# A change to a kernel

A Trainium2 kernel in raw Bass for eight cores. Each change is traced through the code before it is run; then its result is given, and at the end why.

## The inputs

The reference program's inputs, by name, type and shape, before any split over the cores:

~~~text
x: float32 [32, 64, 256]
ctx_2048: float32 [32, 64, 256]
itok_BxS_0_1023: int32 [32, 64]
g_xattn: float32 [4]
g_ffn: float32 [4]
L0_xattn_ln_w: float32 [256]
L0_xattn_ln_b: float32 [256]
L0_xattn_wq: float32 [2048, 256]
L0_xattn_wq_scale: float32 []
L0_xattn_q_in_scale: float32 [256]
L0_xattn_wqx: float32 [2048, 256]
L0_xattn_wqx_scale: float32 []
L0_xattn_qx_in_scale: float32 [256]
L0_xattn_wk: float32 [1024, 256]
L0_xattn_wk_scale: float32 []
L0_xattn_k_in_scale: float32 [256]
L0_xattn_wv: float32 [1024, 256]
L0_xattn_wv_scale: float32 []
L0_xattn_v_in_scale: float32 [256]
L0_xattn_w_kv_x: float32 [2048, 256]
L0_xattn_qln_w: float32 [128]
L0_xattn_qln_b: float32 [128]
L0_xattn_kln_w: float32 [128]
L0_xattn_kln_b: float32 [128]
L0_xattn_qxln_w: float32 [128]
L0_xattn_qxln_b: float32 [128]
L0_xattn_kxln_w: float32 [128]
L0_xattn_kxln_b: float32 [128]
L0_xattn_wproj: float32 [256, 4096]
L0_xattn_proj_w_scale: float32 []
L0_xattn_proj_in_scale: float32 []
L0_xattn_proj_smooth: float32 [4096]
L0_ffn_gate_w: float32 [32, 256]
L0_ffn_wg: float32 [32, 256, 176]
L0_ffn_wu: float32 [32, 256, 176]
L0_ffn_wd: float32 [32, 176, 256]
L0_ffn_swg: float32 [256, 352]
L0_ffn_swu: float32 [256, 352]
L0_ffn_swd: float32 [352, 256]
L1_xattn_q_w: float32 [256, 256]
L1_xattn_q_b: float32 [256]
L1_xattn_k_w: float32 [256, 256]
L1_xattn_k_b: float32 [256]
L1_xattn_v_w: float32 [256, 256]
L1_xattn_v_b: float32 [256]
L1_xattn_k_img_w: float32 [256, 256]
L1_xattn_k_img_b: float32 [256]
L1_xattn_v_img_w: float32 [256, 256]
L1_xattn_v_img_b: float32 [256]
L1_xattn_o_w: float32 [256, 256]
L1_xattn_o_b: float32 [256]
L1_xattn_norm_q_w: float32 [256]
L1_xattn_norm_k_w: float32 [256]
L1_xattn_norm_k_img_w: float32 [256]
L1_ffn_W_up: float32 [1024, 256]
L1_ffn_W_gate: float32 [1024, 256]
L1_ffn_W_down: float32 [256, 1024]
L2_xattn_Wq: float32 [256, 256]
L2_xattn_bq: float32 [256]
L2_xattn_Wkv: float32 [256, 512]
L2_xattn_bkv: float32 [512]
L2_xattn_Wp: float32 [256, 256]
L2_xattn_bp: float32 [256]
L2_ffn_gate_w: float32 [1024, 256]
L2_ffn_gate_b: float32 [1024]
L2_ffn_val_w: float32 [1024, 256]
L2_ffn_val_b: float32 [1024]
L2_ffn_out_w: float32 [256, 1024]
L2_ffn_out_b: float32 [256]
L3_xattn_W_kvc: float32 [256, 64]
L3_xattn_W_dq: float32 [256, 96]
L3_xattn_W_uq: float32 [96, 2048]
L3_xattn_W_qr: float32 [96, 1024]
L3_xattn_W_uk: float32 [64, 2048]
L3_xattn_W_kr: float32 [64, 64]
L3_xattn_W_uv: float32 [64, 2048]
L3_xattn_W_o: float32 [2048, 256]
L3_ffn_w_gate: float32 [1024, 256]
L3_ffn_w_up: float32 [1024, 256]
L3_ffn_w_down: float32 [256, 1024]
~~~

## The kernel

This version passes the check below. Parts that the changes do not touch are left out, as marked.

~~~python
import numpy as np
from contextlib import ExitStack
import concourse.bass as bass
from concourse import mybir
F32 = mybir.dt.float32
BF16 = mybir.dt.bfloat16
F32R = mybir.dt.float32r
I32 = mybir.dt.int32
F8 = mybir.dt.float8e4
I16 = mybir.dt.int16
F16 = mybir.dt.float16
U16 = mybir.dt.uint16
# ... lines 13 to 15 left out
P = 128
CORES = 8
B_ALL, S, D = 32, 64, 256
B = B_ALL // CORES
T = B * S
NT = T // P
T_KEYS = B_ALL * S
NT_KEYS = T_KEYS // P
KD = D // P
BPT = P // S
# ... lines 26 to 28 left out
class Stage:
# ... lines 30 to 37 left out
    def sb(self, name, shape, dt=F32):
        return self.ctx.enter_context(self.nc.sbuf_tensor(f"{self.name}_{name}", shape, dt))
    def ps(self, name, shape, dt=F32):
        return self.ctx.enter_context(self.nc.psum_tensor(f"{self.name}_{name}", shape, dt))
# ... lines 42 to 58 left out
class Steps:
    def __init__(self, eng, sem, first=0):
        self.eng, self.sem, self.first, self.count = eng, sem, first, 0
    def __call__(self, ins):
        self.count += 1
        ins.then_inc(self.sem, 1)
        self.eng.wait_ge(self.sem, self.first + self.count)
# ... lines 66 to 80 left out
ROPE = 64
# ... lines 82 to 105 left out
class RowNorm:
# ... lines 107 to 111 left out
    def count(self, nc, dve, src):
# ... lines 113 to 133 left out
L0_SCALAR_ORDER = (("turned", 1), ("copy_probs", 0), ("normals", 2, 0), ("exp", 1), ("normals", 2, 1), ("scale_out", 0), ("high", 2))
L0_VECTOR_ORDER = (("count", 2, 0), ("quantise", -1, 0), ("shifts", 2, 0), ("quantise", -1, 1), ("count", 2, 1), ("soft", 1), ("shifts", 2, 1), ("norm_probs", 1), ("low", 1))
def l0_xattn(nc, a, env):
    HD = P
    NG, BLOCKS = a["l0_w"].shape[0], a["l0_w"].shape[3]
    HP = (BLOCKS - 4) // 2
    SCALE = float(1.0 / np.sqrt(HD))
# ... lines 141 to 146 left out
    with ExitStack() as hold:
        sb = lambda name, shape, dt=F32: hold.enter_context(nc.sbuf_tensor(f"l0x_{name}", shape, dt))
        keys_home = env.KT[:].rearrange("p j t -> p (j t)").bitcast(F32)
# ... lines 150 to 161 left out
        with Stage(nc, "l0x") as st:
# ... lines 163 to 184 left out
            ps = st.ps("ps", [P, 8, 512])
            ps_ab = ps[:, 0:2, :].rearrange("p a (j c) -> p a j c", c=P)
            ps_n = ps[:, 2:4, :].rearrange("p b c -> p (b c)").rearrange("p (j c) -> p j c", c=P)
            ps_s = ps[:, 4, 0:2 * BPT * S].rearrange("p (a b t) -> p a b t", a=2, b=BPT)
            ps_p = ps[:, 5, 0:2 * P].rearrange("p (a c) -> p a c", a=2)
            ps_o = ps[:, 5:5 + BPT, 2 * P:2 * P + 2 * HP * S].rearrange("p b (c s) -> p b c s", s=S)
# ... lines 191 to 198 left out
            with st.block() as block:
# ... lines 200 to 218 left out
                def _(pool):
# ... lines 220 to 225 left out
                    nc.gpsimd.tensor_copy(env.identb[:], ident[:]).then_inc(ident_made, 1)
# ... lines 227 to 235 left out
                def _(pe):
# ... lines 237 to 262 left out
                    def score(m):
                        pe.wait_ge(g("qk_copied"), m + 1)
                        pe.wait_ge(g("soft_step"), 2 * m)
                        for att in range(2):
                            for b in range(BPT):
                                ins = mm(ps_s[:, att, b, :], qT[:, att, b].rearrange("p h s -> p (h s)"), kT[:, att, b * S:(b + 1) * S], start=True, stop=True)
# ... lines 269 to 275 left out
                    def mix(m):
                        pe.wait_ge(g("p_copied"), m + 1)
                        for att in range(2):
                            for b in range(BPT):
                                rows = slice(b * S, (b + 1) * S)
                                ins = mm(ps_o[:, b, att * HP:(att + 1) * HP, :], value[rows, m % VALUES, att, :], pT[rows, att, :], start=True, stop=True)
# ... lines 282 to 298 left out
                def _(act):
# ... lines 300 to 310 left out
                    def turned(m):
# ... lines 312 to 326 left out
                    def scale_out(m):
                        act.wait_ge(g("o_made"), m + 1)
                        act.wait_ge(g("cat_made"), m)
                        for c in range(2 * HP):
                            ins = nc.scalar.activation(y[:, c, :].rearrange("p (b s) -> p b s", s=S), ps_o[:, :, c, :], ACT.Copy,
# ... lines 332 to 340 left out
                    for part in range(env.PARTS):
                        at = slice(part * env.E, (part + 1) * env.E)
                        nc.scalar.copy(own_expert[at, :], env.identb[at, at]).then_inc(expert_made, 1)
                    act.wait_ge(expert_made, env.PARTS)
                    nc.scalar.copy(env.expert_of[:].rearrange("e (x c) -> e x c", x=env.E),
                                   own_expert[:].unsqueeze(2).to_broadcast([env.PARTS * env.E, env.E, env.expert_of.shape[1] // env.E]))
# ... lines 347 to 364 left out
                    in_turn({"normals": normals, "turned": turned, "exp": exp, "copy_probs": copy_probs, "scale_out": scale_out, "high": high}, L0_SCALAR_ORDER, UNITS)
                @block.vector
                def _(dve):
                    tt, ts = nc.vector.tensor_tensor, nc.vector.tensor_scalar
                    def count(m, att):
# ... lines 370 to 384 left out
                    def soft(m):
# ... lines 386 to 388 left out
                        link(nc.vector.tensor_reduce(top[:], flat(ps_s), AX.X, ALU.max))
                        link(tt(flat(scores[:]), flat(ps_s), top[:].unsqueeze(2).to_broadcast([P, 2 * BPT, S]), ALU.subtract))
# ... lines 391 to 416 left out
                    first.count(nc, dve, X)
# ... lines 418 to 420 left out
                    second.count(nc, dve, h)
# ... lines 422 to 435 left out
                    in_turn({"count": count, "shifts": shifts, "soft": soft, "norm_probs": norm_probs, "quantise": quantise, "low": low}, L0_VECTOR_ORDER, UNITS)
# ... lines 437 to 444 left out
def mx_exponents(nc, link, x, work, shared):
    low = shared[:, 0, 0:x.shape[1] // MX_BLOCK]
# ... lines 447 to 456 left out
def mx_back(nc, clipped, least, out):
    split = lambda v: v.rearrange("p (b i) -> p b i", i=MX_BLOCK)
    blocks = clipped.shape[1] // MX_BLOCK
    return nc.vector.tensor_tensor(split(out), split(clipped), least[:, 0:blocks].unsqueeze(2).to_broadcast([P, blocks, MX_BLOCK]), ALU.mult)
def mx_scale(nc, link, x, eighth, clipped, shared, least, largest):
    blocks = x.shape[1] // MX_BLOCK
# ... lines 463 to 493 left out
class Ahead:
    def __init__(self, nc, a, env, sb):
        self.nc, self.a, self.env = nc, a, env
# ... lines 497 to 507 left out
        names = ("k_loaded", "cleared", "l1f_loaded", "l2f_loaded0", "l2f_loaded1", "l2f_loaded2", "mx_loaded0", "mx_loaded1", "summed", "totalled", "gamma_step",
                 "scaled", "ternary0", "ternary1", "ternary2", "ternary3", "ternary4", "ternary5", "whole", "v_made", "v_copied", "v_step", "v_shifted", "v_clipped", "v_rounded",
                 "k_made", "k_read", "k_step", "parts_made", "mx_step", "mx_made", "turned", "copied")
        self.sem = {name: env.sem(f"ahead_{name}") for name in names}
    def banks(self, st):
        self.ps, self.ps_t = st.ps("ps_ahead", [P, DEPTH, V_CHUNK]), st.ps("ps_turn", [P, 8, P], BF16)
# ... lines 514 to 517 left out
    def load(self, sp):
        a, g, env = self.a, self.sem, self.env
        H = a["l1f_downT"].shape[0]
# ... lines 521 to 525 left out
    def load_mx(self, sp, j):
        w = self.a[("L3_ffn_w_gate", "L3_ffn_w_up")[j]]
        sp.dma_start(self.stage[:, self.MX_PLACE[j], :].rearrange("p (r c) -> p r c", c=w.shape[1]), w.rearrange("(r p) c -> p r c", p=P)).then_inc(self.sem[f"mx_loaded{j}"], 16)
    def load_l2f(self, sp, j):
        w = self.a[("l2f_gateT", "l2f_valT", "l2f_outT")[j]]
        sp.dma_start(self.stage[:, self.L2F_PLACE[j], :].rearrange("p (r c) -> p r c", c=w.shape[1]), w.rearrange("(r p) c -> p r c", p=P)).then_inc(self.sem[f"l2f_loaded{j}"], 16)
# ... lines 532 to 583 left out
    def turn(self, pe, kind, i):
# ... lines 585 to 595 left out
        for j in range(8):
            ins = self.nc.tensor.transpose(self.ps_t[:, j, :], src[j], self.env.identb[:])
        ins.then_inc(g["turned"], 1)
# ... lines 599 to 625 left out
    def whole_values(self, act, o, half):
        act.wait_ge(self.sem["v_clipped"], o + 1)
        if o > 0:
            act.wait_ge(self.sem["turned"], TURN["v", 1] + 1)
        self.nc.scalar.activation(self.rounded[:, half * MX_WIDE:(half + 1) * MX_WIDE], self.half_values(o, half), ACT.Identity,
                                  bias=self.shifts[:, 1:2]).then_inc(self.sem["v_rounded"], 1)
    def ternary(self, i):
        env, j = self.env, i
        H = env.l1f_up.shape[2] // 2
# ... lines 635 to 640 left out
    def round_ternary(self, act, j, step, half):
        g = self.sem
        _, w, out = self.ternary(j)
        rows = slice(half * w.shape[1] // 2, (half + 1) * w.shape[1] // 2)
# ... lines 645 to 655 left out
    def magnitude(self, act, j, step):
        g = self.sem
        _, w, _ = self.ternary(j)
        act.wait_ge(g["l1f_loaded"] if j < 3 else g[f"l2f_loaded{j - 3}"], 48 if j < 3 else 16)
        each, width = SUM_PIECES // w.shape[1], w.shape[1] * w.shape[2] // SUM_PIECES
# ... lines 661 to 665 left out
    def copy(self, act, kind, i):
        env = self.env
        act.wait_ge(self.sem["turned"], TURN[kind, i] + 1)
# ... lines 669 to 671 left out
        elif kind == "k":
            dst, src = env.KT[:, :, i * P:(i + 1) * P], self.ps_t[:]
# ... lines 674 to 690 left out
    def scale(self, dve, i):
        g, env = self.sem, self.env
# ... lines 693 to 696 left out
        count = self.env.l1f_down.shape[1] * P * D
        add, floor = (1e-8, 0.0) if i == 0 else (0.0, 1e-5)
        link = Steps(dve, g["gamma_step"], 2 * i)
        link(self.nc.vector.tensor_scalar(gamma, self.ps[:, 1, 0:last - first], 1.0 / count, add, ALU.mult, ALU.add))
# ... lines 701 to 718 left out
    def round_keys(self, dve, u, part):
# ... lines 720 to 739 left out
        elif part == 2:
# ... lines 741 to 743 left out
            else:
                dve.wait_ge(g["turned"], TURN["k", NT * u - 1] + 1)
# ... lines 746 to 752 left out
    def round_mx(self, dve, i, part):
# ... lines 754 to 773 left out
        else:
            if i > 0:
                dve.wait_ge(g["turned"], TURN["mx", i - 1] + 1)
            nc.vector.tensor_tensor(split(self.mx[:]), split(x), least, ALU.max).then_inc(g["mx_made"], 1)
def l0_ffn(nc, a, env):
    E = a["l0f_gateT"].shape[1]
    TOTAL = a["l0f_down"].shape[0]
    ROUTED = TOTAL - a["L0_ffn_swd"].shape[0]
# ... lines 782 to 788 left out
    PARTS, SLOT = 3, E
    rows = [min(P, TOTAL - b * P) for b in range(NB)]
    X, HT, ident, identb = env.X, env.HT, env.ident, env.identb
    with ExitStack() as hold:
        sb = lambda name, shape, dt=F32: hold.enter_context(nc.sbuf_tensor(f"l0f_{name}", shape, dt))
# ... lines 794 to 808 left out
        with Stage(nc, "l0f_route") as st:
            norm = RowNorm(st, "norm")
            h = env.KT[:].rearrange("p j t -> p (j t)").bitcast(F32)[:, 0:NT * D].rearrange("p (n d) -> p n d", d=D)
# ... lines 812 to 818 left out
            names = ("h_made", "x_turned", "x_copied", "l_made", "step", "exp_made", "found", "one_made", "parts_made", "turned", "copied")
            h_made, x_turned, x_copied, l_made, step, exp_made, found, one_made, parts_made, turned, copied = (st.sem(s) for s in names)
            wide = lambda v: v.unsqueeze(2).to_broadcast([P, NT, E])
            with st.block(clears=False) as block:
# ... lines 823 to 833 left out
                def _(pe):
# ... lines 835 to 852 left out
                    for n in range(NT):
                        ins = nc.tensor.transpose(ps_t[:, n, :], parts[:, n].rearrange("p a e -> p (a e)"), identb[:])
                    ins.then_inc(turned, 1)
                @block.scalar
                def _(act):
# ... lines 858 to 867 left out
                    act.wait_ge(turned, 1)
# ... lines 869 to 871 left out
                def _(dve):
                    tt, ts, link = nc.vector.tensor_tensor, nc.vector.tensor_scalar, Steps(dve, step)
                    norm.count(nc, dve, X)
# ... lines 875 to 981 left out
def l1_xattn(nc, a, env):
    NH = 16
    HD = D // NH
    HH = NH // KD
    EPS = 1e-6
    SCALE = 1.0 / np.sqrt(HD)
    X, ident, CT = env.X, env.ident, env.CT
    Q, K = range(2)
    env.down_x, env.down_loaded = env.ctx.enter_context(nc.sbuf_tensor("down_x", [P, 2, MX_WIDE], F32)), env.sem("down_loaded")
    c_twice = env.c_twice = env.ctx.enter_context(nc.sbuf_tensor("c_twice", [P, KD, NT * BPT, 2, S], F32))
    with Stage(nc, "l1x") as st:
# ... lines 993 to 1002 left out
        PAIRS, WITH_SUMS = NH // 2, 2 * HD + 2
# ... lines 1004 to 1007 left out
        ps = st.ps("ps", [P, 8, 512])
# ... lines 1009 to 1014 left out
        ps_s = [ps[:, 5 + k, :].rearrange("p (h t) -> p h t", t=S) for k in range(KD)]
        ps_p = [[blocks(ps[:, 3 + k, :]) for k in range(KD)], [blocks(bank_t), blocks(bank_k)]]
        ps_o = [bank[:, 0:PAIRS * WITH_SUMS].rearrange("p (j c) -> p j c", c=WITH_SUMS) for bank in (bank_o, bank_q)]
# ... lines 1018 to 1031 left out
        with st.block() as block:
# ... lines 1033 to 1043 left out
            def _(pool):
# ... lines 1045 to 1047 left out
                nc.gpsimd.affine_select(out=head_mask[:], in_=head_mask[:], compare_op=ALU.is_ge, fill=0.0, base=0,
                                        pattern=[[-HD, HH]], channel_multiplier=1).then_inc(g("masked"), 1)
                pool.wait_ge(g("masked"), 1)
                nc.gpsimd.affine_select(out=head_mask[:], in_=head_mask[:], compare_op=ALU.is_ge, fill=0.0, base=HD - 1,
                                        pattern=[[HD, HH]], channel_multiplier=-1).then_inc(g("masked"), 1)
# ... lines 1053 to 1057 left out
                for odd in range(2):
                    nc.gpsimd.memset(values[odd * S:(odd + 1) * S, :, :, 2 * HD + odd:2 * HD + odd + 1], 1.0).then_inc(g("ones_made"), 1)
# ... lines 1060 to 1068 left out
            def _(pe):
# ... lines 1070 to 1086 left out
                def score(n):
                    pe.wait_ge(g(f"keys_made{n}"), BPT)
                    pe.wait_ge(g("q_copied"), n + 1)
                    for k in range(KD):
                        if n > 0:
                            pe.wait_ge(g("scores_moved"), (n - 1) * KD + k + 1)
                        for b in range(BPT):
                            ins = mm(ps_s[k][b * S:(b + 1) * S], qkT[:, Q, n, k, b * S:(b + 1) * S], keys[:, n, b, k], start=True, stop=True)
# ... lines 1095 to 1104 left out
                def mix(n, k):
                    pe.wait_ge(g("p_copied"), n * KD + k + 1)
                    pe.wait_ge(g("ones_made"), 2)
                    for j in range(HH // 2):
                        pair = k * HH // 2 + j
                        for b in range(BPT):
                            ins = mm(ps_o[n][b * S:(b + 1) * S, pair, :], probsT[:, n, k, j, b * S:(b + 1) * S], values[:, n * BPT + b, pair, :], start=True, stop=True)
# ... lines 1112 to 1187 left out
            def _(dve):
# ... lines 1189 to 1204 left out
                def spread_values(n):
# ... lines 1206 to 1209 left out
                    for odd in range(2):
                        rows, cols = slice(odd * S, (odd + 1) * S), slice(odd * HD, (odd + 1) * HD)
                        ins = tt(values[rows, mine, :, cols], ps_v[rows, mine, :].rearrange("p b (j c) -> p b j c", c=2 * HD)[:, :, :, cols],
                                 b_v[rows, :].rearrange("p (j c) -> p j c", c=2 * HD)[:, :, cols].unsqueeze(1).to_broadcast([S, BPT, PAIRS, HD]), ALU.add)
                    ins.then_inc(g("values_made"), 1)
                def soft(n, k):
                    i = n * KD + k
                    dve.wait_ge(g("scores_made"), i + 1)
                    nc.vector.tensor_reduce(top[:, n, k, :], ps_s[k], AX.X, ALU.max).then_inc(g("found"), 1)
                    dve.wait_ge(g("found"), i + 1)
                    tt(scores[:, n, k], ps_s[k], top[:, n, k, :].unsqueeze(2).to_broadcast([P, HH, S]), ALU.subtract).then_inc(g("scores_moved"), 1)
                def scale_out(n):
                    dve.wait_ge(g("o_made"), n + 1)
                    nc.vector.reciprocal(inv[:, n], ps_o[n][:, :, 2 * HD:WITH_SUMS]).then_inc(g("inverted"), 1)
                    dve.wait_ge(g("inverted"), n + 1)
                    by_head = lambda v: v.rearrange("p j (e d) -> p j e d", d=HD)
                    tt(by_head(o[:, n, :].rearrange("p (j c) -> p j c", c=2 * HD)), by_head(ps_o[n][:, :, 0:2 * HD]),
                       inv[:, n].unsqueeze(3).to_broadcast([P, PAIRS, 2, HD]), ALU.mult).then_inc(g("o_scaled"), 1)
# ... lines 1228 to 1232 left out
                row_norm.count(nc, dve, X)
# ... lines 1234 to 1257 left out
def l2_ffn(nc, a, env):
    H = a["l2f_outT"].shape[0]
    HK = H // P
    HALF, HKH = H // 2, HK // 2
    X, identb = env.X, env.identb
    upT, downT, gamma = env.l2f_up, env.l2f_down, env.l2f_gamma
    with Stage(nc, "l2f") as st:
# ... lines 1265 to 1290 left out
        with st.block(clears=False) as block:
# ... lines 1292 to 1303 left out
            def _(dve):
# ... lines 1305 to 1332 left out
                row_norm.count(nc, dve, X)
# ... lines 1334 to 1373 left out
            def _(pe):
                def turn(n):
                    pe.wait_ge(xq_made, n + 1)
                    for k in range(KD):
                        ins = nc.tensor.transpose(ps_x[:, n, k, :], xq[:, n, k * P:(k + 1) * P], identb[:])
# ... lines 1379 to 1392 left out
                def turn_half(n, half):
# ... lines 1394 to 1396 left out
                    for k in range(HKH):
                        at = (half * HKH + k) * P
                        ins = nc.tensor.transpose(ps_i[:, half, k, :], iq[:, n, at:at + P], identb[:])
# ... lines 1400 to 1443 left out
class LowRank:
    LOADS = 7
    def __init__(self, nc, a, env):
        self.nc, self.a = nc, a
        self.ctx = env.ctx.enter_context(ExitStack())
        sb = lambda name, shape, dt=F32: self.ctx.enter_context(nc.sbuf_tensor(f"l3x_{name}", shape, dt))
        self.QC, self.KVC, self.HD, self.NH = a["L3_xattn_W_dq"].shape[1], a["L3_xattn_W_kvc"].shape[1], 128, a["l3x_uq"].shape[1]
# ... lines 1451 to 1454 left out
        raw = lambda name, width: self.ctx.enter_context(nc.sbuf_tensor(f"l3x_{name}", [self.HD, self.NH, width], F32))
# ... lines 1456 to 1487 left out
class DownMx:
    LINKS = (2, 2, 1, 1, 1, 0)
    PIECES = 2
    def __init__(self, nc, a, env, st):
        self.nc, self.a, self.env = nc, a, env
        self.x, self.loaded = env.down_x, env.down_loaded
        self.work, self.shared = st.sb("mx_work", [P, MX_WIDE]), st.sb("mx_shared", [P, 3, MX_WIDE // MX_BLOCK])
        self.out, self.ps = st.sb("mx_out", [P, self.PIECES, MX_WIDE], BF16), st.ps("mx_ps", [P, MX_WIDE // P, P], BF16)
        self.step, self.made, self.turned, self.copied = (st.sem(f"mx_{s}") for s in ("step", "made", "turned", "copied"))
# ... lines 1497 to 1519 left out
    def tensor(self, pe, i):
# ... lines 1521 to 1523 left out
        for j in range(MX_WIDE // P):
            ins = self.nc.tensor.transpose(self.ps[:, j, :], self.out[:, i, j * P:(j + 1) * P], self.env.identb[:])
        ins.then_inc(self.turned, 1)
    def scalar(self, act, i):
        act.wait_ge(self.turned, i + 1)
# ... lines 1529 to 1531 left out
def l1_ffn(nc, a, env):
    H = a["l1f_downT"].shape[0]
    HK = H // P
    X, ident = env.X, env.ident
    upT, downT, gamma = env.l1f_up, env.l1f_down, env.l1f_gamma
    low = env.low_rank = LowRank(nc, a, env)
    with Stage(nc, "l1f") as st:
        row_norm = RowNorm(st, "norm")
        xh, xT = st.sb("xh", [P, NT, D]), st.sb("xT", [P, KD, T])
        act_up, hidden = st.sb("act_up", [P, DEPTH, T]), st.sb("hidden", [P, DEPTH, T])
        out_scale = st.sb("out_scale", [P, 1])
        mx = DownMx(nc, a, env, st)
        BANK = 512
        ps_up, ps_gate, ps_y = (st.ps(s, [P, DEPTH, BANK]) for s in ("ps_up", "ps_gate", "ps_y"))
        ps_x = st.ps("ps_x", [P, NT, KD, P])
        names = ("scale_made", "xh_made", "x_turned", "x_copied", "up_made", "gate_made", "silu_made", "hidden_made", "down_made", "added")
        scale_made, xh_made, x_turned, x_copied, up_made, gate_made, silu_made, hidden_made, down_made, added = (st.sem(s) for s in names)
        with st.block(clears=False) as block:
            @block.sync
            def _(sp):
                low.load(sp)
            @block.gpsimd
            def _(pool):
                row_norm.power(nc, env, pool)
                st.clear_used()
            @block.tensor
            def _(pe):
                def down(b):
                    pe.wait_ge(hidden_made, b + 1)
                    for n in range(NT):
                        ins = nc.tensor.matmul(ps_y[:, n, 0:D], hidden[:, b % DEPTH, n * P:(n + 1) * P], downT[:, b, :], start=(b == 0), stop=(b == HK - 1))
                    ins.then_inc(down_made, 1)
                pe.wait_ge(xh_made, NT)
                for n in range(NT):
                    for k in range(KD):
                        ins = nc.tensor.transpose(ps_x[:, n, k, :], xh[:, n, k * P:(k + 1) * P], ident[:])
                ins.then_inc(x_turned, 1)
                pe.wait_ge(x_copied, 1)
                for b in range(HK):
                    for first, ps, read, done in ((0, ps_up, silu_made, up_made), (H, ps_gate, hidden_made, gate_made)):
                        if b >= DEPTH:
                            pe.wait_ge(read, b - DEPTH + 1)
                        for k in range(KD):
                            ins = nc.tensor.matmul(ps[:, b % DEPTH, 0:T], upT[:, k, first + b * P:first + (b + 1) * P], xT[:, k, :], start=(k == 0), stop=(k == KD - 1))
                        ins.then_inc(done, 1)
                    if b in MX_TURNS_AT:
                        mx.tensor(pe, MX_TURNS_AT.index(b))
                    if b > 0:
                        down(b - 1)
                down(HK - 1)
            @block.scalar
            def _(act):
                act.wait_ge(x_turned, 1)
                nc.scalar.copy(xT[:].rearrange("p k (n t) -> p n k t", t=P), ps_x[:]).then_inc(x_copied, 1)
                for b in range(HK):
                    act.wait_ge(up_made, b + 1)
                    if b >= DEPTH:
                        act.wait_ge(hidden_made, b - DEPTH + 1)
                    nc.scalar.activation(act_up[:, b % DEPTH, :], ps_up[:, b % DEPTH, 0:T], ACT.Silu, scale=gamma[:, 0:1]).then_inc(silu_made, 1)
                    if b in MX_TURNS_AT:
                        mx.scalar(act, MX_TURNS_AT.index(b))
                act.wait_ge(mx.copied, mx.PIECES)
            @block.vector
            def _(dve):
                row_norm.count(nc, dve, X)
                for n in range(NT):
                    row_norm.apply(nc, dve, xh[:, n, :], X, n).then_inc(xh_made, 1)
                nc.vector.tensor_tensor(out_scale[:], gamma[:, 2:3], env.gates[:, 5:6], ALU.mult).then_inc(scale_made, 1)
                for part in MX_PARTS_AT[-1]:
                    mx.vector(dve, *part)
                for b in range(HK):
                    dve.wait_ge(silu_made, b + 1)
                    dve.wait_ge(gate_made, b + 1)
                    if b >= DEPTH:
                        dve.wait_ge(down_made, b - DEPTH + 1)
                    nc.vector.scalar_tensor_tensor(out=hidden[:, b % DEPTH, :], in0=ps_gate[:, b % DEPTH, 0:T], scalar=gamma[:, 1:2], in1=act_up[:, b % DEPTH, :],
                                                   op0=ALU.mult, op1=ALU.mult).then_inc(hidden_made, 1)
                    for part in MX_PARTS_AT.get(b, ()):
                        mx.vector(dve, *part)
                dve.wait_ge(scale_made, 1)
# ... lines 1612 to 1617 stand in the diff
F16_STEP = 2.0 ** -24
L2_BANKS, L2_BANK, L2_PIECES = 7, 512, 3
def score_pieces(units):
    last, all_pieces = [0] * L2_BANKS, []
    for m in range(units):
        at = m * (T_KEYS // L2_BANK) % L2_BANKS
        long_first = at == L2_BANKS - 2
        widths = (2, 1, 1) if long_first else (1, 2, 1)
        firsts = (0, 2, 3) if long_first else (2, 0, 3)
        for k, (width, first) in enumerate(zip(widths, firsts)):
            banks = [(at + b) % L2_BANKS for b in range(width)]
            assert banks == list(range(banks[0], banks[0] + width))
            all_pieces.append((first * L2_BANK, width * L2_BANK, banks[0], max(last[b] for b in banks)))
            for b in banks:
                last[b] = L2_PIECES * m + k + 1
            at += width
    return all_pieces
def l2_xattn(nc, a, env):
    NH, HD, PARTS = L2_HEADS, L2_HEAD, L2_PARTS
    ROWS = PARTS * HD
    QSCALE = float(1.0 / np.sqrt(HD))
    X, ident, identb = env.X, env.ident, env.identb
    with ExitStack() as hold:
        sb = lambda name, shape, dt=F32: hold.enter_context(nc.sbuf_tensor(f"l2x_{name}", shape, dt))
        PAIR, BASE = 2, L2_BASE
        NB2 = NH // PAIR
        QT, KT, V, v_scale = sb("QT", [P, NB2, T], BF16), env.KT, env.V, env.v_scale
        q_scale, minus_q_scale = sb("q_scale", [P, NT, NH]), sb("minus_q_scale", [P, NT, NH])
        w_p = sb("w_p", [P, KD, D])
        p_bias = sb("p_bias", [P, D])
        with Stage(nc, "l2x_queries") as st:
            norm = RowNorm(st, "norm")
            w_q, bias = st.sb("w_q", [P, KD, D]), st.sb("bias", [P, D])
            xh, xT = st.sb("xh", [P, NT, D]), st.sb("xT", [P, KD, T])
            qk, scale, inv = st.sb("qk", [P, NT, D]), st.sb("scale", [P, NT, NH]), st.sb("inv", [P, NT, NH])
            parts_wide = st.sb("parts", [P, NT, NH, BASE], BF16)
            parts = parts_wide[:, :, :, 0:ROWS].rearrange("p n h (a d) -> p (n h) a d", d=HD)
            low, FEW = env.low_rank, 5
            ps_w = st.ps("ps_w", [P, low.PLACES, 512])
            ps_x, ps_q = st.ps("ps_x", [P, NT, KD, P]), st.ps("ps_q", [P, NT, D])
            ps_t = st.ps("ps_t", [P, NT, NB2, P], BF16)
            names = ("cleared", "loaded", "xh_made", "x_turned", "x_copied", "projected", "step", "parts_made", "turned", "copied")
            cleared, loaded, xh_made, x_turned, x_copied, projected, step, parts_made, turned, copied = (st.sem(s) for s in names)
            with st.block(clears=False) as block:
                @block.sync
                def _(sp):
                    sp.dma_start(w_q[:], a["L2_xattn_Wq"].rearrange("(k p) o -> p k o", p=P)).then_inc(loaded, 16)
                    sp.dma_start(bias[:], a["L2_xattn_bq"].partition_broadcast(P)).then_inc(loaded, 16)
                    sp.dma_start(w_p[:], a["L2_xattn_Wp"].rearrange("(k p) o -> p k o", p=P)).then_inc(loaded, 16)
                    sp.dma_start(p_bias[:], a["L2_xattn_bp"].partition_broadcast(P)).then_inc(loaded, 16)
                @block.gpsimd
                def _(pool):
                    norm.power(nc, env, pool)
                    pool.wait_ge(x_turned, 1)
                    nc.gpsimd.memset(parts_wide[:], 0.0).then_inc(cleared, 1)
                    st.clear_used()
                @block.tensor
                def _(pe):
                    low.multiply(pe, ps_w, range(FEW))
                    pe.wait_ge(xh_made, NT)
                    for t in range(NT):
                        for k in range(KD):
                            ins = nc.tensor.transpose(ps_x[:, t, k, :], xh[:, t, k * P:(k + 1) * P], ident[:])
                    ins.then_inc(x_turned, 1)
                    pe.wait_ge(loaded, 64)
                    pe.wait_ge(x_copied, 1)
                    for t in range(NT):
                        for k in range(KD):
                            ins = nc.tensor.matmul(ps_q[:, t, :], xT[:, k, t * P:(t + 1) * P], w_q[:, k, :], start=(k == 0), stop=(k == KD - 1))
                    ins.then_inc(projected, 1)
                    low.multiply(pe, ps_w, range(FEW, low.NH))
                    pe.wait_ge(parts_made, 1)
                    for t in range(NT):
                        for j in range(NB2):
                            ins = nc.tensor.transpose(ps_t[:, t, j, :], parts_wide[:, t, PAIR * j:PAIR * (j + 1), :].rearrange("p h r -> p (h r)"), identb[:])
                        ins.then_inc(turned, 1)
                @block.scalar
                def _(act):
                    low.copy(act, ps_w, range(FEW))
                    act.wait_ge(x_turned, 1)
                    nc.scalar.copy(xT[:].rearrange("p k (n t) -> p n k t", t=P), ps_x[:]).then_inc(x_copied, 1)
                    low.copy(act, ps_w, range(FEW, low.NH))
                    act.wait_ge(low.copied, low.NH)
                    for t in range(NT):
                        act.wait_ge(turned, t + 1)
                        nc.scalar.copy(QT[:, :, t * P:(t + 1) * P], ps_t[:, t]).then_inc(copied, 1)
                @block.vector
                def _(dve):
                    tt, ts = nc.vector.tensor_tensor, nc.vector.tensor_scalar
                    link = Steps(dve, step)
                    heads = qk[:].rearrange("p n (h d) -> p (n h) d", d=HD)
                    flat = lambda v: v[:].rearrange("p n h -> p (n h)")
                    wide = lambda v: flat(v).unsqueeze(2).to_broadcast([P, NT * NH, HD])
                    norm.count(nc, dve, X)
                    for n in range(NT):
                        norm.apply(nc, dve, xh[:, n, :], X, n).then_inc(xh_made, 1)
                    dve.wait_ge(projected, 1)
                    link(tt(qk[:], ps_q[:], bias[:].unsqueeze(1).to_broadcast([P, NT, D]), ALU.add))
                    link(ts(qk[:], qk[:], QSCALE, None, ALU.mult))
                    link(nc.vector.tensor_reduce(flat(scale), heads, AX.X, ALU.max, apply_absolute_value=True))
                    link(ts(scale[:], scale[:], 1.0 / 127.0, LEAST, ALU.mult, ALU.max))
                    link(nc.vector.reciprocal(inv[:], scale[:]))
                    link(tt(heads, heads, wide(inv), ALU.mult))
                    link(ts(qk[:], qk[:], ROUND, -ROUND, ALU.add, ALU.add))
                    link(ts(qk[:], qk[:], 127.0, -127.0, ALU.min, ALU.max))
                    link(nc.vector.tensor_copy(q_scale[:], scale[:]))
                    link(ts(minus_q_scale[:], scale[:], -1.0, None, ALU.mult))
                    dve.wait_ge(cleared, 1)
                    for part in range(PARTS):
                        link(nc.vector.tensor_copy(parts[:, :, part, :], heads))
                    dve.sem_inc(parts_made, 1)
        out = sb("out", [P, NT, D])
        with Stage(nc, "l2x") as st:
            WIDE, TURNS_OUT = T_KEYS // 2, L2_LAG + 1
            HT8 = NT_KEYS // 2
            UNITS = NH * NT
            pieces = score_pieces(UNITS)
            LN255 = float(np.log(255.0))
# ... lines 1736 to 1742 stand in the diff
            half = lambda j: slice(j * WIDE, (j + 1) * WIDE)
            bank_of = lambda bank, width: ps_s[:, bank * L2_BANK:bank * L2_BANK + width]
            read_by = lambda m, j: L2_PIECES * (m + 1) if j else L2_PIECES * m + (1 if pieces[L2_PIECES * m][1] == WIDE else 2)
            larger_found = st.sem("larger_found")
            with st.block() as block:
                @block.sync
                def _(sp):
                    for m in range(UNITS):
                        p = m % TURNS_OUT
                        if m >= TURNS_OUT:
                            sp.wait_ge(o_made, m - TURNS_OUT + 1)
                        for j in range(2):
                            sp.wait_ge(exp_made, read_by(m, j))
# ... lines 1756 to 1761 stand in the diff
                        first, width, bank, free_after = pieces[L2_PIECES * m + k]
                        if free_after > 0:
                            pe.wait_ge(exp_made, free_after)
                        for c in range(0, width, L2_BANK):
# ... lines 1766 to 1778 stand in the diff
                    in_turn({"score": score, "mix": mix}, L2_TENSOR_ORDER, UNITS)
                @block.scalar
                def _(act):
                    def exp(m, k):
                        h, n = divmod(m, NT)
                        group, of_group = divmod(h, L2_GROUP)
                        first, width, bank, _ = pieces[L2_PIECES * m + k]
                        if k == 0:
                            if m >= TURNS_OUT:
                                for j in range(2):
                                    act.wait_ge(turned[m % TURNS_OUT][j], 16 * (m // TURNS_OUT))
                            act.wait_ge(shift_made, m + 1)
                            if n == 0 and of_group == 0 and group >= DEPTH:
                                act.wait_ge(summed, 3 * (group - DEPTH + 1))
                        nc.scalar.activation(r[:, m % TURNS_OUT, first:first + width], bank_of(bank, width), ACT.Exp, scale=q_scale[:, n, h:h + 1],
                                             bias=shift[:, m % DEPTH:m % DEPTH + 1], accum_out=sums[:, group % DEPTH, n, of_group, k:k + 1]).then_inc(exp_made, 1)
                    for m in range(UNITS):
                        for k in range(L2_PIECES):
                            exp(m, k)
                @block.vector
                def _(dve):
                    def find(m, k):
                        _, width, bank, _ = pieces[L2_PIECES * m + k]
                        dve.wait_ge(s_made, L2_PIECES * m + k + 1)
                        if m >= DEPTH and k == 0:
                            dve.wait_ge(larger_found, m - DEPTH + 1)
                        nc.vector.tensor_reduce(top[:, m % DEPTH, k:k + 1], bank_of(bank, width), AX.X, ALU.max).then_inc(topped, 1)
                    def largest(m):
                        p = slice(m % DEPTH, m % DEPTH + 1)
                        dve.wait_ge(topped, L2_PIECES * (m + 1))
                        if m >= DEPTH:
                            dve.wait_ge(shift_made, m - DEPTH + 1)
                        nc.vector.tensor_reduce(larger[:, p], top[:, m % DEPTH, :], AX.X, ALU.max).then_inc(larger_found, 1)
                    def move(m):
                        h, n = divmod(m, NT)
                        p = slice(m % DEPTH, m % DEPTH + 1)
                        if m >= DEPTH:
                            dve.wait_ge(exp_made, L2_PIECES * (m - DEPTH + 1))
                        dve.wait_ge(larger_found, m + 1)
                        nc.vector.tensor_scalar(shift[:, p], larger[:, p], minus_q_scale[:, n, h:h + 1], LN255, ALU.mult, ALU.add).then_inc(shift_made, 1)
                    def finish(m):
                        group, of_group = divmod(m, NT * L2_GROUP)
                        if of_group < NT * L2_GROUP - 1:
                            return
                        link = Steps(dve, summed, 3 * group)
                        if group > 0:
                            dve.wait_ge(out_made, group)
                        dve.wait_ge(exp_made, L2_PIECES * (m + 1))
                        link(nc.vector.tensor_reduce(total[:], sums[:, group % DEPTH], AX.X, ALU.add))
                        link(nc.vector.reciprocal(total[:], total[:]))
                        link(nc.vector.tensor_scalar(total[:], total[:], LEAST, 1.0 / F16_STEP, ALU.max, ALU.mult))
                        dve.wait_ge(o_made, m + 1)
                        cols = slice(group * L2_GROUP * HD, (group + 1) * L2_GROUP * HD)
                        by_head = lambda v: v.rearrange("p n (h d) -> p n h d", d=HD)
                        nc.vector.tensor_tensor(by_head(out[:, :, cols]), by_head(ps_o[:]),
                                                total[:].unsqueeze(3).to_broadcast([P, NT, L2_GROUP, HD]), ALU.mult).then_inc(out_made, 1)
                    in_turn({"find": find, "largest": largest, "move": move, "finish": finish}, L2_VECTOR_ORDER, UNITS)
        with Stage(nc, "l2x_out") as st:
            oT, y = st.sb("oT", [P, KD, T]), st.sb("y", [P, NT, D])
            ps_t, ps_y = st.ps("ps_t", [P, KD, T]), st.ps("ps_y", [P, NT, D])
            turned, scaled, y_made, y_read, added = (st.sem(s) for s in ("turned", "scaled", "y_made", "y_read", "added"))
            with st.block() as block:
                @block.tensor
                def _(pe):
                    for k in range(KD):
                        for n in range(NT):
                            ins = nc.tensor.transpose(ps_t[:, k, n * P:(n + 1) * P], out[:, n, k * P:(k + 1) * P], ident[:])
                    ins.then_inc(turned, 1)
                    pe.wait_ge(scaled, KD)
                    for n in range(NT):
                        for k in range(KD):
                            ins = nc.tensor.matmul(ps_y[:, n, :], oT[:, k, n * P:(n + 1) * P], w_p[:, k, :], start=(k == 0), stop=(k == KD - 1))
                    ins.then_inc(y_made, 1)
                @block.scalar
                def _(act):
                    act.wait_ge(turned, 1)
                    for k in range(KD):
                        nc.scalar.activation(oT[:, k, :], ps_t[:, k, :], ACT.Copy, scale=v_scale[:, k:k + 1]).then_inc(scaled, 1)
                @block.vector
                def _(dve):
# ... lines 1859 to 1862 left out
def l3_xattn(nc, a, env):
    low = env.low_rank
    QC, KVC, HD, NH, LR, HALF, q_up, v_out = low.QC, low.KVC, low.HD, low.NH, low.LR, ROPE // 2, low.q_up, low.v_out
    LOOKBACK = 8
    SCALE = float(1.0 / np.sqrt(HD + ROPE).astype(np.float32))
    BIG = 1e30
    HH, UNITS, PAIRS = NH // 2, 2 * NT, NH // 4
    X, ident, identb, CT = env.X, env.ident, env.identb, env.CT
    with Stage(nc, "l3x") as st:
# ... lines 1872 to 1882 left out
        old_keys = env.KT[:].rearrange("p j t -> p (j t)").bitcast(F32)
# ... lines 1884 to 1889 left out
        ps = st.ps("ps", [P, 8, 512])
# ... lines 1891 to 1894 left out
        ps_s = lambda u: ps[:, 6 + u % 2, :].rearrange("p (h t) -> p h t", t=S)
        ps_p = lambda u: ps[:, q_bank(u), :].rearrange("p (j t) -> p j t", t=P)
        ps_o = lambda u: ps[:, q_bank(u) + 1, :].rearrange("p (j t) -> p j t", t=P)
# ... lines 1898 to 1909 left out
        wide_heads = lambda v: v.unsqueeze(1).to_broadcast([P, HH, *v.shape[1:]])
# ... lines 1911 to 1913 left out
        with st.block(clears=False) as block:
# ... lines 1915 to 1933 left out
            def _(pe):
# ... lines 1935 to 1956 left out
                def score(u):
# ... lines 1958 to 1962 left out
                    mm(ps_s(u), identb[:], wide_heads(bias[:, n, :]), start=True, stop=False)
                    pe.wait_ge(g("qT_copied"), u + 1)
                    for h in range(HH):
                        for b in range(BPT):
                            ins = mm(ps_s(u)[rows_of(b), h, :], qT[:, u, h, rows_of(b)], keysT[:, n * P + b * S:n * P + (b + 1) * S], start=False, stop=(h == HH - 1))
# ... lines 1968 to 1975 left out
                def mix(u):
# ... lines 1977 to 1979 left out
                    for b in range(BPT):
                        ins = mm(ps_o(u)[:, :, rows_of(b)], values[:, tile_of(u) * BPT + b].rearrange("p h c -> p (h c)"), probsT[:, u, :, rows_of(b)], start=True, stop=True)
# ... lines 1982 to 2044 left out
            def _(act):
# ... lines 2046 to 2057 left out
                def copy_mix(u):
                    act.wait_ge(g("o_made"), u + 1)
                    nc.scalar.copy(oT[:, u], ps_o(u)).then_inc(g("o_copied"), 1)
# ... lines 2061 to 2098 left out
            def _(dve):
# ... lines 2100 to 2123 left out
                def soft(u):
                    dve.wait_ge(g("scores_made"), u + 1)
                    nc.vector.tensor_reduce(top[:, u, :], ps_s(u), AX.X, ALU.max).then_inc(g("found"), 1)
                    dve.wait_ge(g("found"), u + 1)
                    tt(scores[:, u], ps_s(u), wide_keys(top[:, u, :]), ALU.subtract).then_inc(g("moved"), 1)
# ... lines 2129 to 2139 left out
                row_norm.count(nc, dve, X)
# ... lines 2141 to 2159 left out
def l3_ffn(nc, a, env):
    H = a["L3_ffn_w_gate"].shape[0]
    HK = H // P
    HALF, HKH = H // 2, HK // 2
    X, identb = env.X, env.identb
    upT, downT = env.l3f_up, env.l3f_down
    with Stage(nc, "l3f") as st:
# ... lines 2167 to 2186 left out
        with st.block(clears=False) as block:
# ... lines 2188 to 2192 left out
            def _(dve):
                row_norm.count(nc, dve, X)
                def round_x(n, p):
# ... lines 2196 to 2198 left out
                    assert link.count == X_LINKS
                    dve.wait_ge(xq_made, n + 1)
                def round_inter(n):
# ... lines 2202 to 2208 left out
                    assert link.count == MX_LINKS - 1
# ... lines 2210 to 2227 left out
            def _(pe):
                def up(n, p):
# ... lines 2230 to 2232 left out
                    for k in range(KD):
                        ins = nc.tensor.transpose(ps_x[:, p, k, :], xq[:, p, k * P:(k + 1) * P], identb[:])
# ... lines 2235 to 2243 left out
                def turn_half(n, half):
# ... lines 2245 to 2247 left out
                    for k in range(HKH):
                        at = (half * HKH + k) * P
                        ins = nc.tensor.transpose(ps_i[:, half, k, :], iq[:, at:at + P], identb[:])
# ... lines 2251 to 2286 left out
class Env:
    def __init__(self, nc, a, ctx):
        sb = lambda name, shape, dt=F32: ctx.enter_context(nc.sbuf_tensor(name, shape, dt))
# ... lines 2290 to 2294 left out
        self.small = sb("small", [P, a["small"].shape[1]])
        self.E, self.PARTS = a["l0f_gateT"].shape[1], 3
        self.ident = sb("ident", [P, P])
        self.identb = sb("identb", [P, P], BF16)
# ... lines 2299 to 2302 left out
    def keep(self, nc, a):
        sb = lambda name, shape, dt=F32: self.ctx.enter_context(nc.sbuf_tensor(name, shape, dt))
        for layer, hidden, dt in (("l3f", a["L3_ffn_w_gate"].shape[0], BF16), ("l2f", a["l2f_outT"].shape[0], BF16), ("l1f", a["l1f_downT"].shape[0], F32)):
# ... lines 2306 to 2312 left out
        self.KT = sb("KT", [P, L2_HEADS // 2, T_KEYS], BF16)
# ... lines 2314 to 2316 left out
        self.expert_of = self.routing.enter_context(nc.sbuf_tensor(
            "expert_of", [self.PARTS * self.E, a["l0f_down"].shape[0] - a["L0_ffn_swd"].shape[0]], BF16))
        early = lambda name, shape: self.routing.enter_context(nc.sbuf_tensor(name, shape, F32))
# ... lines 2320 to 2324 left out
        env = Env(nc, a, ctx)
# ... lines 2326 to 2331 left out
def laid_out(v):
    heads = v["L0_xattn_wk"].shape[0] // P
# ... lines 2334 to 2357 left out
    for w in ("uq", "uk", "uv"):
        old = v.pop(f"L3_xattn_W_{w}")
        v[f"l3x_{w}"] = old.reshape(old.shape[0], -1, P).transpose(2, 1, 0)
    v["l3x_o"] = v.pop("L3_xattn_W_o").reshape(-1, P, D).transpose(1, 0, 2)
    return v
def kernel(**inputs):
# ... lines 2364 to 2375 left out
    a = {name[3:]: nc.dram_tensor(name, v.shape, mybir.dt.from_np(v.dtype), kind="ExternalInput").ap() for name, v in arrays[0].items()}
# ... lines 2377 to 2380 left out
~~~

## The check

Each version is built for the chip and then run in the instruction-level simulator with its race detector on. The run must end, and the outputs must be finite and agree with the reference within bounds. A version can fail by a data race, a semaphore race, a deadlock, NaN or inf, wrong values, a read of memory that it has not written, or a refusal by the build. The simulator fills memory that was never written with NaN and refuses most reads of bytes that still belong to an earlier tile.

## Change 1, to the kernel above

~~~diff
--- before.py
+++ after.py
@@ -1612,6 +1612,7 @@
                 dve.wait_ge(down_made, HK)
                 nc.vector.scalar_tensor_tensor(out=X[:], in0=ps_y[:, :, 0:D], scalar=out_scale[:], in1=X[:], op0=ALU.mult, op1=ALU.add).then_inc(added, 1)
 L2_LAG = 2
+WARM_BETWEEN, WARM_MIX = 3, 2
 L2_TENSOR_ORDER = (("score", 1, 2), ("score", 2, 0), ("score", 2, 1), ("mix", -L2_LAG))
 L2_VECTOR_ORDER = (("find", 1, 2), ("largest", 1), ("move", 1), ("find", 2, 0), ("find", 2, 1), ("finish", -L2_LAG))
 L2_GROUP = 4
@@ -1736,7 +1737,9 @@
             r, rT = st.sb("r", [P, TURNS_OUT, T_KEYS], I16), st.sb("rT", [P, TURNS_OUT, NT_KEYS, P], I16)
             top, larger, shift = st.sb("top", [P, DEPTH, L2_PIECES]), st.sb("larger", [P, DEPTH]), st.sb("shift", [P, DEPTH])
             sums, total = st.sb("sums", [P, DEPTH, NT, L2_GROUP, L2_PIECES]), st.sb("total", [P, NT, L2_GROUP])
-            ps_s, ps_o = st.ps("ps_s", [P, L2_BANKS * L2_BANK]), st.ps("ps_o", [P, NT, L2_GROUP * HD])
+            ps_s, last_bank = st.ps("ps_s", [P, L2_BANKS * L2_BANK]), st.ps("last_bank", [P, L2_BANK])
+            ps_o = last_bank[:, 0:NT * L2_GROUP * HD].rearrange("p (n c) -> p n c", n=NT)
+            unread = last_bank[:, NT * L2_GROUP * HD:]
             names = ("s_made", "topped", "shift_made", "exp_made", "o_made", "summed", "out_made")
             s_made, topped, shift_made, exp_made, o_made, summed, out_made = (st.sem(s) for s in names)
             turned = [[st.sem(f"turned{p}{j}") for j in range(2)] for p in range(TURNS_OUT)]
@@ -1756,6 +1759,9 @@
                             sp.dma_start_transpose(rT[:, p, j * HT8:(j + 1) * HT8, :], r[:, p, half(j)]).then_inc(turned[p][j], 16)
                 @block.tensor
                 def _(pe):
+                    def keep_warm(count):
+                        for _ in range(count):
+                            nc.tensor.matmul(unread, env.identb[:], KT[:, 0, 0:unread.shape[1]], start=True, stop=True)
                     def score(m, k):
                         h, n = divmod(m, NT)
                         rows = slice(h % PAIR * BASE, (h % PAIR + 1) * BASE)
@@ -1766,13 +1772,17 @@
                             ins = nc.tensor.matmul(bank_of(bank, width)[:, c:c + L2_BANK], QT[rows, h // PAIR, n * P:(n + 1) * P],
                                                    KT[rows, h // PAIR, first + c:first + c + L2_BANK], start=True, stop=True)
                         ins.then_inc(s_made, 1)
+                        mixed = m - (1 if k == L2_PIECES - 1 else 2) - L2_LAG - 1
+                        if (mixed + 1) % (NT * L2_GROUP) > 0:
+                            keep_warm(WARM_BETWEEN)
                     def mix(m):
                         h, n = divmod(m, NT)
-                        for j in range(2):
-                            pe.wait_ge(turned[m % TURNS_OUT][j], 16 * (m // TURNS_OUT + 1))
                         group, of_group = divmod(h, L2_GROUP)
                         if n == 0 and of_group == 0:
                             pe.wait_ge(out_made, group)
+                        keep_warm(WARM_MIX)
+                        for j in range(2):
+                            pe.wait_ge(turned[m % TURNS_OUT][j], 16 * (m // TURNS_OUT + 1))
                         for t in range(NT_KEYS):
                             ins = nc.tensor.matmul(ps_o[:, n, of_group * HD:(of_group + 1) * HD], rT[:, m % TURNS_OUT, t, :].bitcast(F16), V[:, t, h * HD:(h + 1) * HD], start=(t == 0), stop=(t == NT_KEYS - 1))
                         ins.then_inc(o_made, 1)
~~~

### Trace

1. Hunks in order.
 - Two constants: `WARM_BETWEEN, WARM_MIX = 3, 2`.
 - `ps_o` becomes a view of a full-bank tensor `last_bank`; `unread` is the rest of that bank.
 - `keep_warm` adds matmuls into `unread`, reading `env.identb` and `KT`.
 - `score` calls it under a test on `mixed`.
 - `mix` puts its `out_made` wait first, then two warm matmuls, then the `turned` waits. No semaphore is added.

2. Space and shapes. T = 4*64 = 256, so NT = 2. `ps_s` is 7*512 fp32, seven banks; `last_bank` is 512 fp32, one bank; eight in all. HD is set outside the printed lines. Two heads share 128 partitions through `BASE`, and `ROWS = PARTS * HD` must fit 64. With HD 32, `ps_o` takes 2*4*32 = 256 columns and `unread` has 256; with HD 16 they are 128 and 384. Each warm output stays within 512 fp32 of one bank. `ps_o[:, n, ...]` and `by_head(ps_o[:])` see the same [P, NT, 4*HD] shape as before.

3. Operands. `env.identb[:]` is [128, 128] bf16 and `KT[:, 0, 0:unread.shape[1]]` is [128, 256] or [128, 384] bf16, both in SBUF; the output is fp32 PSUM. K is 128 on both sides. Legal for TensorE.

4. Could the warm read of `KT` meet unwritten or unfinished bytes? After score(0,0) it reads partitions 64 to 127 too, which that score does not. `score` uses `rows = slice(h % PAIR * BASE, ...)`, so heads 0 and 1 together read all 128 partitions of pair 0, padding rows included, and the three pieces cover all 2048 columns. No wait for `KT` stands anywhere in `score`; only `exp_made` for banks. Its bytes are therefore complete before this block's tensor queue begins. `identb` was already used in the preceding query stage's transposes.

5. Does a warm `start=True` break an accumulation in the same bank? The Trainium skill's PSUM page says `first_mm` clears the written bits of the whole 2 KiB bank in the written quadrants, but not the data. The open group is `for t in range(NT_KEYS)`, 16 matmuls with no call between them. Warm matmuls stand before t = 0 or in a later score. Completed columns keep their data, and the next unit opens with `start=(t == 0)`. Clearing bits under finished columns is also what each following mix does to its neighbours.

6. Does PE write the bank while VectorE reads `ps_o`? Different columns do not help: the skill's PSUM page makes the hazard bank by quadrant. The only reader is `finish`, once every 8 units, between `o_made` of unit 8g+7 and `out_made`. The body of `in_turn` is left out; the tuple offsets give step i as score(i+1,2), score(i+2,0), score(i+2,1), mix(i-2).
 - score(i+1,2): mixed = i+1-1-2-1 = i-3.
 - score(i+2,0) and score(i+2,1): mixed = i+2-2-2-1 = i-3.
 The last mix issued is indeed i-3.

7. Run it. Score(0,0): mixed = -5, -4 % 8 = 4, warm, with no reader yet. At i = 2, mixed = -1, 0 % 8 = 0, skipped; mix(0) waits `out_made` >= 0. At i = 9, mixed = 6, warm, then mix(7) warms before its own matmuls and raises `o_made` to 8. At i = 10, score(11,2), score(12,0), score(12,1): mixed = 7, all skipped. Mix(8) has n = 0 and of_group = 0, so it waits `out_made` >= 1 before `keep_warm(WARM_MIX)`. At i = 11, mixed = 8, warm is allowed again. The final mix has no score after it. The read window stays closed to PE.

8. Are earlier warm writes finished when `finish` starts? TensorE matmuls complete in program order per the skill's TensorE page, and `dve.wait_ge(o_made, m + 1)` follows the last matmul's increment. That covers the warm writes preceding it.

9. Could moving the wait deadlock? Mix(8) needs `out_made` 1 from finish(7). Finish(7) needs `exp_made` 24 and `o_made` 8, and in its queue sits after find(11,0) and find(11,1), whose scores PE issued at step 9. The `turned` waits guard only `rT`, and still precede its reads. No later PE work is required, so no cycle forms.

10. Weighing. Nothing found remains open. The riskiest new access is a warm write into the bank of `ps_o` beside the VectorE read in `finish`; it is closed by `if (mixed + 1) % (NT * L2_GROUP) > 0` and by `pe.wait_ge(out_made, group)` now standing before the warm calls. The unseen `in_turn` is the residual uncertainty. Forecast: the check is passed.

Verdict before the run: it passes the check (chance of passing: 91 in 100).

### Result

The version passed the check. It also gave the right result on a Trainium2 chip.

## Why change 1 passed

A near version failed with a data race:

~~~text
PsumBankConflict: PSUM bank conflict (core 0): DVE READ(l2x_last_bank) and the earlier PE WRITE(l2x_last_bank) both use PSUM bank 7, partitions 0-31, and nothing orders them: the earlier instruction is PE instruction #1650 and engine DVE is only synchronized with PE instructions through #1642.
Prior Instruction I-5695 :  PE Matmult out=[dt.float32@l2x_last_bank_set+128:[[512, 128], [1, 384]]] in=[dt.bfloat16@KT_set:[[16384, 128], [1, 384]], dt.bfloat16@identb_set:[[128, 128], [1, 128]]] start_tensor_calc=True stop_tensor_calc=True tile_size=(128, 128) tile_position=(0, 0) 
[cut]
~~~

From that version to this one:

~~~diff
--- before.py
+++ after.py
@@ -1773,5 +1773,5 @@
                                                    KT[rows, h // PAIR, first + c:first + c + L2_BANK], start=True, stop=True)
                         ins.then_inc(s_made, 1)
-                        mixed = m - (1 if k == L2_PIECES - 1 else 2) - L2_LAG
+                        mixed = m - (1 if k == L2_PIECES - 1 else 2) - L2_LAG - 1
                         if (mixed + 1) % (NT * L2_GROUP) > 0:
                             keep_warm(WARM_BETWEEN)
~~~

The place most easily broken is the VectorE read of `ps_o` in `finish`, because the warm matmuls write other columns of the same bank. The PSUM skill page makes the hazard bank by quadrant, so disjoint columns do not help. The near version's message agrees: bank 7, partitions 0-31.

At step i of the tensor order the three scores come before mix(i-2), so the last mix issued is i-3. The passing line gives `mixed` = i-3: score(11,2), score(12,0) and score(12,1) all get 7, and 8 % 8 = 0 skips the warm calls. Mix(8) then takes `pe.wait_ge(out_made, group)` before `keep_warm(WARM_MIX)`.

Without the final `- 1`, `mixed` is i-2. The skip falls on the scores before mix(7), while those after it get 8 and warm up while `finish(7)` may still be reading. The message names a `KT`/`identb` matmul writing 384 columns from offset 128, that is `unread`. DVE is ordered only through PE #1642, likely the last matmul of the group's last mix. One score matmul, three warm, one score and three warm then reach #1650. The unit is not named, so the count is a likely fit.

The trace in hindsight. The forecast was right, and for the right cause. Steps 6 and 7 decided it: the last mix issued is i-3, the guard matches that number, and the moved `out_made` wait covers the next group's start. Recounted: -5 for score(0,0), 7 at i = 10, 24 for `exp_made` and 16 matmuls per mix all hold. Steps 6, 7 and 9 rest on the left-out body of `in_turn`; the pass and the near version's failure fit the order assumed. Step 2 left HD open between 32 and 16; the 384 columns at offset 128 fix it at 16. Step 4 inferred that `KT` is complete from the absence of a wait in `score`; the pass supports this.

To carry over. When filler matmuls go into a PSUM bank that another engine also reads, count which unit's result was issued last at each filler, and check that the guard's offset closes exactly the span from that result to the reader's release.
